# A change to a kernel

A Trainium2 kernel in raw Bass. Each change is traced through the code before it is run; then its result is given, and at the end why.

## The inputs

The reference program's inputs, by name, type and shape:

~~~text
x: float32 [16, 1024, 256]
adj: float32 [16, 1024, 1024]
L0_gnn_W1: float32 [5, 256, 512]
L0_gnn_b1: float32 [5, 512]
L0_gnn_W2: float32 [5, 512, 256]
L0_gnn_b2: float32 [5, 256]
L0_gnn_fusion_w: float32 [5]
L1_gnn_W: float32 [256, 256]
L1_gnn_bW: float32 [256]
L1_gnn_wai: float32 [1, 256]
L1_gnn_bai: float32 [1]
L1_gnn_waj: float32 [1, 256]
L1_gnn_baj: float32 [1]
L2_gnn_eps: float32 [1]
L2_gnn_W1: float32 [256, 512]
L2_gnn_b1: float32 [512]
L2_gnn_W2: float32 [512, 256]
L2_gnn_b2: float32 [256]
L3_gnn_epsilon: float32 []
L3_gnn_W1: float32 [256, 1024]
L3_gnn_b1: float32 [1024]
L3_gnn_rms_weight: float32 [1024]
L3_gnn_W2: float32 [1024, 256]
L3_gnn_b2: float32 [256]
~~~

## The kernel

This version passes the check below. Parts that the changes do not touch are left out, as marked.

~~~python
from contextlib import ExitStack
import concourse.bass as bass
from concourse import mybir
F32 = mybir.dt.float32
F32R = mybir.dt.float32r
ALU = mybir.AluOpType
ACT = mybir.ActivationFunctionType
AX = mybir.AxisListType
P = 128
GRAPHS, NODES, D = 16, 1024, 256
NT = NODES // P
DT = D // P
HALF = 512
CR = 2
HID2, HID3 = 512, 1024
HT2, HT3 = HID2 // P, HID3 // P
LN_EPS, RMS_EPS = 1e-5, 1e-6
SLOPE = 0.2
MASKED, SINK = -9.0e15, -1.0e9
L0_NODES, L0_HID = 25, 512
GROUP_RUNS = [[(0, 25)], [(0, 9)], [(0, 1), (9, 6)], [(6, 3), (12, 3)], [(3, 3), (9, 3)]]
NG = len(GROUP_RUNS)
PAD = 32
PER = P // PAD
T0 = GRAPHS // PER
def group_size(g):
    return sum(n for _, n in GROUP_RUNS[g])
def row(ap):
    return ap.rearrange("(a n) -> a n", a=1)
def adj_resnorm(nc, x, adj, L0_W1, L0_b1, L0_W2, L0_b2, L0_fusion_w, W, bW, wai, bai, waj, baj,
                eps2, L2_W1, L2_b1, L2_W2, L2_b2, eps3, L3_W1, L3_b1, rms_w, L3_W2, L3_b2, out):
    x_l0 = nc.dram_tensor("x_after_l0", (GRAPHS, L0_NODES, D), F32, kind="Internal").ap()
    with ExitStack() as ctx:
        def sb(name, shape, dt=F32, c=ctx):
            return c.enter_context(nc.sbuf_tensor(name, shape, dt))
        def sem(name):
            return ctx.enter_context(nc.semaphore(name))
# ... lines 38 to 55 left out
        banks = [ctx.enter_context(nc.psum_tensor(f"bank{i}", [P, HALF], F32)) for i in range(8)]
# ... lines 57 to 64 left out
def prologue(nc, ctx, sem, banks, ident, ones, WT_hi, WT_lo, W12_hi, W12_lo, W13_hi, W13_lo,
# ... lines 66 to 69 left out
    ROWS = T0 * P
    KH = L0_HID // P
    with ExitStack() as pro:
        def sb(name, shape, dt=F32):
            return pro.enter_context(nc.sbuf_tensor(name, shape, dt))
# ... lines 75 to 94 left out
        AT = sb("AT", [P, NG, T0, P])
        XaT = [sb(f"XaT{g}", [P, DT, GRAPHS * group_size(g)]) for g in range(NG)]
        H1 = sb("H1", [P, 2, KH, T0 * PER, PAD])
        Z = sb("Z", [P, 2, T0, D])
# ... lines 99 to 120 left out
        with nc.Block() as block:
# ... lines 122 to 146 left out
                def column(dst, src):
                    act.dma_start(dst, src).then_inc(s_cload, 16)
# ... lines 149 to 218 left out
                def step(ins):
                    steps[0] += 1
                    ins.then_inc(s_dve, 1)
                    dve.wait_ge(s_dve, steps[0])
# ... lines 223 to 260 left out
                def bank():
                    dve.wait_ge(s_mm, n[0] + 1)
                    n[0] += 1
                    return banks[(n[0] - 1) % 6]
# ... lines 265 to 301 left out
            def _(pe):
                n = [0]
                def bank():
                    if n[0] >= 6:
                        pe.wait_ge(s_ev, n[0] - 5)
                    n[0] += 1
                    return banks[(n[0] - 1) % 6]
# ... lines 309 to 374 left out
                for g in range(NG):
# ... lines 376 to 385 left out
                    for t in range(T0):
                        dst = bank()
                        nc.tensor.matmul(dst[:, 0:D], AT[:, g, t, :], Z[:, g % 2, t, :],
                                         start=True, stop=True).then_inc(s_mm, 1)
def layers(nc, sb, sem, banks, ident, ones, WT_hi, WT_lo, W12_hi, W12_lo, W13_hi, W13_lo,
           W22, W23, b12, b13, rms_col, bW_row, b22_row, b23_row, v_rows, c_cols,
# ... lines 392 to 432 left out
    s_hid_mm, s_relu = sem("hidden_bank_written"), sem("hidden2_relu")
    s_sq, s_sq_sum = sem("hidden3_squared"), sem("squares_added")
    s_rms_sum, s_ms, s_rms, s_rms_row = sem("squares_summed"), sem("mean_square"), sem("rms_factor"), sem("rms_row")
    s_scaled, s_silu = sem("hidden_scaled"), sem("hidden_silu")
    s_out, s_res = sem("out_bank_written"), sem("residual_added")
    s_stats, s_aggr, s_var, s_rstd, s_y, s_bias = ([sem(f"{n}_l{l}") for l in range(4)] for n in (
        "stats", "aggregates", "variance", "rstd", "normed", "bias_added"))
    s_x_hi, s_x_lo = sem("x_hi"), sem("x_lo")
    s_diag = sem("diagonal_added")
    s_cov = sem("bias_scaled")
    s_sums, s_ai, s_aj, s_shift = sem("attention_sums"), sem("ai_columns"), sem("aj_columns"), sem("shift_and_floor")
    s_mask, s_leaky, s_masked, s_top, s_exp = sem("mask"), sem("leaky"), sem("masked"), sem("row_tops"), sem("exps")
    s_sink_arg, s_sink, s_den0, s_rden, s_den = (sem("sink_arg"), sem("sink"), sem("den"), sem("rden"),
                                                 sem("denominators"))
    HALF_TILES = range(4)
    TURN_AT = {3: 3, 4: 4, 5: 5, 7: 6}
    USES = 2 * NT + 1
    def turn_att_use(b, k):
        return b * USES + 1 + k
    def turn_aj_use(b):
        return b * USES
    def turn_col_use(b, k):
        return b * USES + 1 + NT + k
    def hi_use(b, k, col):
        return b * 2 * NT + (NT if col else 0) + k
    def agg_count(b, layer, h):
        return b * 6 + 2 * (layer - 1) + h + 1
    def out_count(b, layer, h, j):
        return b * 12 + 4 * (layer - 1) + 2 * h + j + 1
    def hid_count(b, layer, h, m):
        return b * 24 + (h * HT2 if layer == 2 else 2 * HT2 + h * HT3) + m + 1
    def hid3_count(b, h, m):
        return b * 2 * HT3 + h * HT3 + m + 1
    def half_count(b, h):
        return b * 2 + h + 1
    def x_count(b, norm, t):
        return b * 3 * NT + norm * NT + t + 1
    def tiles(h):
        return range(4 * h, 4 * h + 4)
    with nc.Block() as block:
        @block.sync
        def _(sp):
            def load_x(b, t, buf):
                dst = x_bufs[buf][:, t, :]
                if t == 0:
                    sp.dma_start(dst[0:L0_NODES], x_l0[b]).then_inc(s_x_in[0], 16)
                    sp.dma_start(dst[L0_NODES:P], x[b, L0_NODES:P, :]).then_inc(s_x_in[0], 16)
                else:
                    sp.dma_start(dst, x[b, t * P:(t + 1) * P, :]).then_inc(s_x_in[t], 16)
            def load_row(b, t):
                sp.dma_start(att[:, t, :], adj[b, t * P:(t + 1) * P, :]).then_inc(s_att_in[t], 16)
            def store(b, t, buf):
                sp.wait_ge(s_y[3], b * NT + t + 1)
                sp.dma_start(out[b, t * P:(t + 1) * P, :], x_bufs[buf][:, t, :]).then_inc(s_stored[t], 16)
            def next_x(b, t, buf):
                sp.wait_ge(s_stored[t], (b - 1) * 16)
                load_x(b, t, buf)
            def graph(b, buf, first, last):
                if first:
                    sp.wait_ge(s_y[0], NT)
                if not first:
                    for t in tiles(0):
                        store(b - 1, t, 1 - buf)
                if not last:
                    for t in tiles(0):
                        if first:
                            load_x(b + 1, t, 1 - buf)
                        else:
                            next_x(b + 1, t, 1 - buf)
                    sp.wait_ge(s_turned[1], turn_att_use(b, NT - 1) + 1)
                    for t in range(4):
                        load_row(b + 1, t)
                if not first:
                    for t in tiles(1):
                        store(b - 1, t, 1 - buf)
                if not last:
                    for t in tiles(1):
                        if first:
                            load_x(b + 1, t, 1 - buf)
                        else:
                            next_x(b + 1, t, 1 - buf)
                if not last:
                    for k in range(4, NT):
                        load_row(b + 1, k)
            for t in range(NT):
                load_x(0, t, 0)
            for t in range(NT):
                load_row(0, t)
            graph(0, 0, True, False)
            with sp.Fori(0, GRAPHS // 2 - 1) as j:
                graph(j * 2 + 1, 1, False, False)
                graph(j * 2 + 2, 0, False, False)
            graph(GRAPHS - 1, 1, False, True)
            for t in range(NT):
                store(GRAPHS - 1, t, 1)
# ... lines 528 to 530 left out
        def _(pe):
            def turn_free(i, use):
                pe.wait_ge(s_turn_free[i], use)
            def turn_att(b, k):
                for i in range(2):
                    turn_free(i, turn_att_use(b, k))
                    if k == 0 and i == 0:
                        pe.wait_ge(s_exp, (b + 1) * NT)
                    for j in HALF_TILES:
                        mm = nc.tensor.transpose(turn_bank[i][:, j * P:(j + 1) * P],
                                                 att[:, 4 * i + j, k * P:(k + 1) * P], ident[:])
                    mm.then_inc(s_turned[i], 1)
            def turn_col(b, k):
                pe.wait_ge(s_diag, b * NT + k + 1)
                for i in range(2):
                    turn_free(i, turn_col_use(b, k))
                    for j in HALF_TILES:
                        mm = nc.tensor.transpose(turn_bank[i][:, j * P:(j + 1) * P],
                                                 adj_col[:, k % CR, 4 * i + j, :], ident[:])
                    mm.then_inc(s_turned[i], 1)
            def aj_rows(b, first):
                pe.wait_ge(s_aj, b + 1)
                for i in range(2):
                    if not first:
                        turn_free(i, turn_aj_use(b))
                    for j in HALF_TILES:
                        t = 4 * i + j
                        mm = nc.tensor.matmul(turn_bank[i][:, j * P:(j + 1) * P], aj[:, t:t + 1].to_broadcast([P, P]),
                                              ident[:], start=True, stop=True)
                    mm.then_inc(s_turned[i], 1)
            def turned(use):
                for i in range(2):
                    pe.wait_ge(s_turn_free[i], use + 1)
            def x_ready(b, layer, k):
                pe.wait_ge(s_x_lo, x_count(b, layer - 1, k))
            def agg_step(layer, k, h):
                cols = slice(h * HALF, (h + 1) * HALF)
                extra = layer == 2 and k // 4 == h
                for d in range(DT):
                    dst = agg_pair[h][d]
                    hi, lo = x_hi[:, k, d * P:(d + 1) * P], x_lo[:, k, d * P:(d + 1) * P]
                    done = k == NT - 1
                    nc.tensor.matmul(dst[:], hi, mt_hi[:, k, cols], start=k == 0, stop=False)
                    nc.tensor.matmul(dst[:], hi, mt_lo[:, k, cols], start=False, stop=False)
                    mm = nc.tensor.matmul(dst[:], lo, mt_hi[:, k, cols], start=False, stop=done and not extra)
                    if extra:
                        own = dst[:, (k % 4) * P:(k % 4 + 1) * P]
                        nc.tensor.matmul(own, hi, cI2_hi[:], start=False, stop=False)
                        nc.tensor.matmul(own, hi, cI2_lo[:], start=False, stop=False)
                        mm = nc.tensor.matmul(own, lo, cI2_hi[:], start=False, stop=done)
                if k == NT - 1:
                    mm.then_inc(s_agg, 1)
            def a_ready(b, layer, h):
                pe.wait_ge(s_a_lo, agg_count(b, layer, h))
            def out_free(b, layer, h, j):
                n = 4 * (layer - 1) + 2 * h + j
                pe.wait_ge(s_res, b * 12 + n - 1)
            def attention_out(b, h, first):
                a_ready(b, 1, h)
                for j in range(2):
                    if not (first and h == 0):
                        out_free(b, 1, h, j)
                    for t in range(2):
                        dst = out_bank[j][:, t * D:(t + 1) * D]
                        cols = slice((2 * j + t) * P, (2 * j + t + 1) * P)
                        for d in range(DT):
                            for n, (l, r) in enumerate(((a_hi, WT_hi), (a_hi, WT_lo), (a_lo, WT_hi))):
                                mm = nc.tensor.matmul(dst, l[:, d, cols], r[:, d, :], start=(d == 0 and n == 0),
                                                      stop=(d == DT - 1 and n == 2))
                    mm.then_inc(s_out, 1)
            def hidden_tile(b, layer, h, m):
                i = h * (HT2 if layer == 2 else HT3) + m
                if i >= 2:
                    if layer == 2:
                        pe.wait_ge(s_relu, b * 2 * HT2 + i - 1)
                    else:
                        pe.wait_ge(s_sq, b * 2 * HT3 + i - 1)
                w_hi, w_lo = (W12_hi, W12_lo) if layer == 2 else (W13_hi, W13_lo)
                cols = slice(m * P, (m + 1) * P)
                for d in range(DT):
                    for n, (l, r) in enumerate(((w_hi, a_hi), (w_hi, a_lo), (w_lo, a_hi))):
                        mm = nc.tensor.matmul(hid_bank[i % 2][:], l[:, d, cols], r[:, d, :], start=(d == 0 and n == 0),
                                              stop=(d == DT - 1 and n == 2))
                mm.then_inc(s_hid_mm, 1)
            def second_step(b, layer, h, m):
                W2, count = (W22, HT2) if layer == 2 else (W23, HT3)
                if m == 0:
                    for j in range(2):
                        out_free(b, layer, h, j)
                if layer == 2:
                    pe.wait_ge(s_relu, b * 2 * HT2 + h * HT2 + m + 1)
                    src = hid[:, h * HT2 + m, :]
                else:
                    pe.wait_ge(s_silu, hid3_count(b, h, m))
                    src = hid[:, m, :]
                for t in HALF_TILES:
                    mm = nc.tensor.matmul(out_bank[t // 2][:, t % 2 * D:(t % 2 + 1) * D], src[:, t * P:(t + 1) * P],
                                          W2[:, m, :], start=(m == 0 and t % 2 == 0), stop=(m == count - 1 and t % 2 == 1))
                    if m == count - 1 and t % 2 == 1:
                        mm.then_inc(s_out, 1)
            def rms_sum(b, h):
                pe.wait_ge(s_sq_sum, b * 2 * (HT3 - 1) + (h + 1) * (HT3 - 1))
                out_free(b, 3, h, 0)
                for j in HALF_TILES:
                    mm = nc.tensor.matmul(sum_bank[:, j:j + 1], sq_sum[:, j * P:(j + 1) * P], ones[:, 0:1],
                                          start=True, stop=True)
                mm.then_inc(s_rms_sum, 1)
            def rms_row(b, h):
                pe.wait_ge(s_rms, half_count(b, h))
                if h == 0:
                    a_ready(b, 3, 1)
                else:
                    pe.wait_ge(s_scaled, hid3_count(b, 0, HT3 - 1))
                for j in HALF_TILES:
                    mm = nc.tensor.matmul(row_bank[:, j * P:(j + 1) * P],
                                          rms[:, h, j:j + 1].to_broadcast([P, P]), ident[:], start=True, stop=True)
                mm.then_inc(s_rms_row, 1)
            def graph(b, first, last):
                for k in range(NT):
                    if k == 0 and not first:
                        pe.wait_ge(s_sq, b * 2 * HT3)
                    x_ready(b, 1, k)
                    turned(turn_att_use(b, k))
                    agg_step(1, k, 0)
                    if not first and k == 1:
                        rms_sum(b - 1, 1)
                    if not first and k == 3:
                        rms_row(b - 1, 1)
                if not first:
                    for m in range(HT3):
                        second_step(b - 1, 3, 1, m)
                for k in range(4):
                    agg_step(1, k, 1)
                attention_out(b, 0, first)
                agg_step(1, 4, 1)
                turn_col(b, 0)
                agg_step(1, 5, 1)
                agg_step(1, 6, 1)
                turn_col(b, 1)
                agg_step(1, 7, 1)
                turn_col(b, 2)
                attention_out(b, 1, first)
                turn_col(b, 3)
                for k in range(NT - 2):
                    turned(turn_col_use(b, k))
                    x_ready(b, 2, k)
                    for h in range(2):
                        agg_step(2, k, h)
                    if k + 4 < NT:
                        turn_col(b, k + 4)
                    elif k == 5 and not last:
                        aj_rows(b + 1, False)
                for h in range(2):
                    for k in range(NT - 2, NT):
                        turned(turn_col_use(b, k))
                        x_ready(b, 2, k)
                        agg_step(2, k, h)
                for h in range(2):
                    a_ready(b, 2, h)
                    for m in range(HT2):
                        hidden_tile(b, 2, h, m)
                    for m in range(HT2):
                        second_step(b, 2, h, m)
                for k in range(4):
                    x_ready(b, 3, k)
                    for h in range(2):
                        agg_step(3, k, h)
                for k in range(4, NT):
                    x_ready(b, 3, k)
                    agg_step(3, k, 0)
                for k in range(4, 6):
                    agg_step(3, k, 1)
                a_ready(b, 3, 0)
                for m in range(HT3):
                    hidden_tile(b, 3, 0, m)
                for k in range(6, NT):
                    agg_step(3, k, 1)
                rms_sum(b, 0)
                if not last:
                    turn_att(b + 1, 0)
                rms_row(b, 0)
                if not last:
                    turn_att(b + 1, 1)
                    turn_att(b + 1, 2)
                for m in range(HT3):
                    second_step(b, 3, 0, m)
                    hidden_tile(b, 3, 1, m)
                    if not last and m in TURN_AT:
                        turn_att(b + 1, TURN_AT[m])
                if not last:
                    turn_att(b + 1, 7)
            aj_rows(0, True)
            for k in range(NT):
                turn_att(0, k)
            graph(0, True, False)
            with pe.Fori(0, GRAPHS // 2 - 1) as j:
                graph(j * 2 + 1, False, False)
                graph(j * 2 + 2, False, False)
            graph(GRAPHS - 1, False, True)
            rms_sum(GRAPHS - 1, 1)
            rms_row(GRAPHS - 1, 1)
# ... lines 732 to 734 left out
        def _(act):
            def turn_hi(b, k, col):
                use = turn_col_use(b, k) if col else turn_att_use(b, k)
                for i in range(2):
                    act.wait_ge(s_turned[i], use + 1)
                    nc.scalar.activation(mt_hi[:, k, i * HALF:(i + 1) * HALF], turn_bank[i][:], ACT.Copy)\
                      .then_inc(s_turn_hi[i], 1)
            def load_col(b, k):
                nc.scalar.dma_start(adj_col[:, k % CR],
                                    adj[b, :, k * P:(k + 1) * P].rearrange("(t p) m -> p t m", p=P))\
                  .then_inc(s_col_in[k % CR], 16)
            def turn_col_hi(b, k, last):
                turn_hi(b, k, True)
                if k + CR < NT:
                    load_col(b, k + CR)
                elif not last:
                    load_col(b + 1, k + CR - NT)
            def cover_bias(b, t):
                if t >= 4:
                    act.wait_ge(s_bias[0], b * NT + t - 3)
                else:
                    act.wait_ge(s_den, b + 1)
                nc.scalar.activation(bias_tmp[:, t % 4, :], bW_row[:], ACT.Copy, scale=covered[:, t:t + 1])\
                  .then_inc(s_cov, 1)
            def agg_hi(b, layer, h):
                act.wait_ge(s_agg, agg_count(b, layer, h))
                if h == 1:
                    used, count = {1: (s_out, out_count(b, 1, 0, 1)), 2: (s_hid_mm, hid_count(b, 2, 0, HT2 - 1)),
                                   3: (s_hid_mm, hid_count(b, 3, 0, HT3 - 1))}[layer]
                    act.wait_ge(used, count)
                for d in range(DT):
                    ins = nc.scalar.activation(a_hi[:, d, :], agg_pair[h][d][:], ACT.Copy)
                ins.then_inc(s_a_hi, 1)
            def x_high(b, norm, t, buf):
                act.wait_ge(s_y[norm], b * NT + t + 1)
                nc.scalar.activation(x_hi[:, t, :], x_bufs[buf][:, t, :], ACT.Copy).then_inc(s_x_hi, 1)
            def exp(b, t):
                act.wait_ge(s_top, b * NT + t + 1)
                nc.scalar.activation(att[:, t, :], att[:, t, :], ACT.Exp, bias=neg_top[:, t:t + 1],
                                     accum_out=total[:, t:t + 1]).then_inc(s_exp, 1)
            def sink_exp(b):
                act.wait_ge(s_sink_arg, b + 1)
                nc.scalar.activation(sink[:], sink_arg[:], ACT.Exp).then_inc(s_sink, 1)
            def relu(b, h, m):
                act.wait_ge(s_hid_mm, hid_count(b, 2, h, m))
                nc.scalar.activation(hid[:, h * HT2 + m, :], hid_bank[m % 2][:], ACT.Relu,
                                     bias=b12[:, m:m + 1]).then_inc(s_relu, 1)
            def square(b, h, m):
                act.wait_ge(s_hid_mm, hid_count(b, 3, h, m))
                src = hid_bank[m % 2][:]
                nc.scalar.activation(hid[:, m, :], src, ACT.Identity, bias=b13[:, m:m + 1])
                if m == 0:
                    dst = sq_sum[:]
                else:
                    if m >= 3:
                        act.wait_ge(s_sq_sum, b * 2 * (HT3 - 1) + h * (HT3 - 1) + m - 2)
                    elif h == 1:
                        act.wait_ge(s_sq_sum, b * 2 * (HT3 - 1) + HT3 - 1)
                    dst = sq[:, m % 2, :]
                nc.scalar.activation(dst, src, ACT.Square, bias=b13[:, m:m + 1]).then_inc(s_sq, 1)
            def silu(b, h, m):
                act.wait_ge(s_scaled, hid3_count(b, h, m))
                h_m = hid[:, m, :]
                nc.scalar.activation(h_m, h_m, ACT.Silu).then_inc(s_silu, 1)
            def graph(b, buf, first, last):
                if not first:
                    for m in range(HT3):
                        silu(b - 1, 1, m)
                for t in tiles(0):
                    cover_bias(b, t)
                agg_hi(b, 1, 0)
                for t in tiles(1):
                    cover_bias(b, t)
                turn_col_hi(b, 0, last)
                turn_col_hi(b, 1, last)
                for t in tiles(0):
                    x_high(b, 1, t, buf)
                agg_hi(b, 1, 1)
                turn_col_hi(b, 2, last)
                turn_col_hi(b, 3, last)
                x_high(b, 1, 4, buf)
                x_high(b, 1, 5, buf)
                turn_col_hi(b, 4, last)
                x_high(b, 1, 6, buf)
                x_high(b, 1, 7, buf)
                for k in range(5, NT):
                    turn_col_hi(b, k, last)
                agg_hi(b, 2, 0)
                for m in range(HT2):
                    relu(b, 0, m)
                if not last:
                    exp(b + 1, 0)
                agg_hi(b, 2, 1)
                for m in range(HT2):
                    relu(b, 1, m)
                if not last:
                    exp(b + 1, 1)
                    exp(b + 1, 2)
                for t in tiles(0):
                    x_high(b, 2, t, buf)
                if not last:
                    exp(b + 1, 3)
                    exp(b + 1, 4)
                for t in tiles(1):
                    x_high(b, 2, t, buf)
                if not last:
                    exp(b + 1, 5)
                agg_hi(b, 3, 0)
                if not last:
                    exp(b + 1, 6)
                    exp(b + 1, 7)
                    sink_exp(b + 1)
                for m in range(HT3):
                    square(b, 0, m)
                agg_hi(b, 3, 1)
                if not last:
                    turn_hi(b + 1, 0, False)
                    turn_hi(b + 1, 1, False)
                silu(b, 0, 0)
                silu(b, 0, 1)
                if not last:
                    turn_hi(b + 1, 2, False)
                for m in range(HT3):
                    if m + 2 < HT3:
                        silu(b, 0, m + 2)
                    square(b, 1, m)
                    if not last:
                        if m in TURN_AT:
                            turn_hi(b + 1, TURN_AT[m], False)
                        x_high(b + 1, 0, m, 1 - buf)
                if not last:
                    turn_hi(b + 1, 7, False)
            for k in range(CR):
                load_col(0, k)
            for t in range(NT):
                exp(0, t)
            sink_exp(0)
            for k in range(NT):
                x_high(0, 0, k, 0)
                turn_hi(0, k, False)
            graph(0, 0, True, False)
            with act.Fori(0, GRAPHS // 2 - 1) as j:
                graph(j * 2 + 1, 1, False, False)
                graph(j * 2 + 2, 0, False, False)
            graph(GRAPHS - 1, 1, False, True)
            for m in range(HT3):
                silu(GRAPHS - 1, 1, m)
        @block.gpsimd
        def _(pool):
            def rstd_of(b, norm, h):
                pool.wait_ge(s_var[norm], half_count(b, h))
                own = slice(4 * h, 4 * h + 4)
                nc.gpsimd.tensor_tensor(rstd[:, norm, own], ve[:, norm, own], neg_half[:, 0:4], ALU.pow)\
                  .then_inc(s_rstd[norm], 1)
            def x_low(b, norm, t, buf):
                pool.wait_ge(s_x_hi, x_count(b, norm, t))
                nc.gpsimd.tensor_tensor(x_lo[:, t, :], x_bufs[buf][:, t, :], x_hi[:, t, :].bitcast(F32),
                                        ALU.subtract).then_inc(s_x_lo, 1)
            def add_bias(b, norm, t, buf):
                own = x_bufs[buf][:, t, :]
                bias = (b22_row if norm == 1 else b23_row)[:]
                nc.gpsimd.tensor_tensor(own, own, bias, ALU.add).then_inc(s_bias[norm], 1)
            def add_covered_bias(b, t, buf):
                own = x_bufs[buf][:, t, :]
                pool.wait_ge(s_cov, b * NT + t + 1)
                nc.gpsimd.tensor_tensor(own, own, bias_tmp[:, t % 4, :], ALU.add).then_inc(s_bias[0], 1)
            def diagonal(b, k):
                uses = len(range(k % CR, NT, CR))
                pool.wait_ge(s_col_in[k % CR], b * 16 * uses + 16 * (k // CR + 1))
                own = adj_col[:, k % CR, k, :]
                nc.gpsimd.tensor_tensor(own, own, cI3[:], ALU.add).then_inc(s_diag, 1)
            def rms_of(b, h):
                pool.wait_ge(s_ms, half_count(b, h))
                nc.gpsimd.tensor_tensor(rms[:, h, :], ms[:, h, :], neg_half[:, 0:4], ALU.pow).then_inc(s_rms, 1)
            def graph(b, buf, first, last):
                if not first:
                    rms_of(b - 1, 1)
                    rstd_of(b - 1, 3, 0)
                diagonal(b, 0)
                diagonal(b, 1)
                for t in range(NT):
                    add_covered_bias(b, t, buf)
                if not last:
                    rstd_of(b + 1, 0, 0)
                if not first:
                    rstd_of(b - 1, 3, 1)
                rstd_of(b, 1, 0)
                diagonal(b, 2)
                for t in tiles(0):
                    x_low(b, 1, t, buf)
                diagonal(b, 3)
                rstd_of(b, 1, 1)
                for t in tiles(1):
                    x_low(b, 1, t, buf)
                    diagonal(b, t)
                    if t == 5 and not last:
                        rstd_of(b + 1, 0, 1)
                for t in range(NT):
                    add_bias(b, 1, t, buf)
                rstd_of(b, 2, 0)
                for t in tiles(0):
                    x_low(b, 2, t, buf)
                    add_bias(b, 2, t, buf)
                rstd_of(b, 2, 1)
                for t in tiles(1):
                    x_low(b, 2, t, buf)
                for t in tiles(1):
                    add_bias(b, 2, t, buf)
                rms_of(b, 0)
                if not last:
                    for t in range(NT):
                        x_low(b + 1, 0, t, 1 - buf)
            for h in range(2):
                rstd_of(0, 0, h)
            for t in range(NT):
                x_low(0, 0, t, 0)
            graph(0, 0, True, False)
            with pool.Fori(0, GRAPHS // 2 - 1) as j:
                graph(j * 2 + 1, 1, False, False)
                graph(j * 2 + 2, 0, False, False)
            graph(GRAPHS - 1, 1, False, True)
            rms_of(GRAPHS - 1, 1)
            rstd_of(GRAPHS - 1, 3, 0)
            rstd_of(GRAPHS - 1, 3, 1)
        @block.vector
        def _(dve):
            def hold(place):
                nc.vector.tensor_copy(held[:, place:place + 1], ones[:, 0:1])
            def turn_lo(b, k, col):
                use = hi_use(b, k, col)
                for i in range(2):
                    dve.wait_ge(s_turn_hi[i], use + 1)
                    cols = slice(i * HALF, (i + 1) * HALF)
                    nc.vector.tensor_tensor(mt_lo[:, k, cols], turn_bank[i][:], mt_hi[:, k, cols].bitcast(F32),
                                            ALU.subtract).then_inc(s_turn_free[i], 1)
            def aj_copy(b):
                for i in range(2):
                    dve.wait_ge(s_turned[i], turn_aj_use(b) + 1)
                    cols = slice(i * HALF, (i + 1) * HALF)
                    nc.vector.tensor_copy(aj_row[:, cols], turn_bank[i][:])
                    nc.vector.tensor_scalar(aj_row2[:, cols], turn_bank[i][:], SLOPE, None, ALU.mult)\
                      .then_inc(s_turn_free[i], 1)
            def agg_lo(b, layer, h):
                dve.wait_ge(s_a_hi, agg_count(b, layer, h))
                for d in range(DT):
                    ins = nc.vector.tensor_tensor(a_lo[:, d, :], agg_pair[h][d][:], a_hi[:, d, :].bitcast(F32),
                                                  ALU.subtract)
                ins.then_inc(s_a_lo, 1)
            def residual(b, layer, h, buf):
                x_res = x_bufs[buf]
                for j in range(2):
                    t = 4 * h + 2 * j
                    dve.wait_ge(s_out, out_count(b, layer, h, j))
                    dve.wait_ge(s_bias[layer - 1], b * NT + t + 2)
                    if layer == 1:
                        for i in range(2):
                            ins = nc.vector.scalar_tensor_tensor(
                                out=x_res[:, t + i, :], in0=out_bank[j][:, i * D:(i + 1) * D],
                                scalar=rden[:, t + i:t + i + 1], in1=x_res[:, t + i, :], op0=ALU.mult, op1=ALU.add)
                    else:
                        own = x_res[:, t:t + 2, :].rearrange("p t n -> p (t n)")
                        ins = nc.vector.tensor_tensor(own, out_bank[j][:], own, ALU.add)
                    ins.then_inc(s_res, 1)
            def statistics(b, layer, h, buf):
                mv, stats = mvs[layer], stat0 if layer == 0 else stat
                if layer == 0:
                    for t in tiles(h):
                        dve.wait_ge(s_x_in[t], b * (32 if t == 0 else 16) + (32 if t == 0 else 16))
                else:
                    dve.wait_ge(s_res, out_count(b, layer, h, 1))
                for t in tiles(h):
                    ins = nc.vector.bn_stats(stats[:, t % 4, :], x_bufs[buf][:, t, :])
                ins.then_inc(s_stats[layer], 1)
                dve.wait_ge(s_stats[layer], half_count(b, h))
                hold(2 * layer + h)
                for t in tiles(h):
                    ins = nc.vector.bn_aggr(mv[:, t, :], stats[:, t % 4, :])
                ins.then_inc(s_aggr[layer], 1)
                dve.wait_ge(s_aggr[layer], half_count(b, h))
                own = slice(4 * h, 4 * h + 4)
                nc.vector.tensor_scalar(ve[:, layer, own], mv[:, own, 1], LN_EPS, None, ALU.add).then_inc(s_var[layer], 1)
            def normalize(b, layer, h, buf):
                mv = mvs[layer]
                dve.wait_ge(s_rstd[layer], half_count(b, h))
                for t in tiles(h):
                    own = x_bufs[buf][:, t, :]
                    nc.vector.tensor_scalar(own, own, mv[:, t, 0:1], rstd[:, layer, t:t + 1],
                                            ALU.subtract, ALU.mult).then_inc(s_y[layer], 1)
            def attention_sums(b, ts, buf):
                for t in ts:
                    dve.wait_ge(s_y[0], b * NT + t + 1)
                    for n, q in enumerate((qi, qj)):
                        nc.vector.scalar_tensor_tensor(
                            out=prod, in0=x_bufs[buf][:, t, :], scalar=1.0, in1=v_rows[:, n, :],
                            op0=ALU.mult, op1=ALU.mult, accum_out=q[:, t:t + 1]).then_inc(s_sums, 1)
                        dve.wait_ge(s_sums, b * 2 * NT + 2 * t + n + 1)
            def attention_columns(b):
                nc.vector.tensor_scalar(aj[:], qj[:], c_cols[:, 1:2], None, ALU.add).then_inc(s_aj, 1)
                nc.vector.tensor_scalar(ai[:], qi[:], c_cols[:, 0:1], None, ALU.add).then_inc(s_ai, 1)
                dve.wait_ge(s_ai, b + 1)
                nc.vector.tensor_scalar(shift[:], ai[:], SLOPE - 1.0, None, ALU.mult)
                nc.vector.tensor_scalar(floor[:], ai[:], -1.0, SINK, ALU.mult, ALU.add).then_inc(s_shift, 1)
            def scores(b, t):
                dve.wait_ge(s_att_in[t], (b + 1) * 16)
                own = att[:, t, :]
                if t == 0:
                    dve.wait_ge(s_shift, b + 1)
                    for i in range(2):
                        dve.wait_ge(s_turn_free[i], turn_aj_use(b) + 1)
                if t > 0:
                    dve.wait_ge(s_masked, b * NT + t)
                nc.vector.tensor_scalar(neg_mask[:], own, 0.0, MASKED, ALU.is_le, ALU.mult).then_inc(s_mask, 1)
                dve.wait_ge(s_mask, b * NT + t + 1)
                nc.vector.scalar_tensor_tensor(out=own, in0=aj_row2[:], scalar=shift[:, t:t + 1],
                                               in1=aj_row[:], op0=ALU.add, op1=ALU.max).then_inc(s_leaky, 1)
                dve.wait_ge(s_leaky, b * NT + t + 1)
                if t == 0:
                    hold(8)
                else:
                    negated_top(b, t - 1)
                nc.vector.tensor_tensor_reduce(out=own, in0=own, in1=neg_mask[:], scale=1.0, scalar=-3.0e38,
                                               op0=ALU.add, op1=ALU.max, accum_out=top[:, t:t + 1]).then_inc(s_masked, 1)
                if t == NT - 1:
                    negated_top(b, t)
            def negated_top(b, t):
                dve.wait_ge(s_masked, b * NT + t + 1)
                nc.vector.tensor_scalar(neg_top[:, t:t + 1], top[:, t:t + 1], floor[:, t:t + 1], -1.0,
                                        ALU.max, ALU.mult).then_inc(s_top, 1)
            def denominators(b):
                dve.wait_ge(s_top, (b + 1) * NT)
                nc.vector.tensor_tensor(sink_arg[:], floor[:], neg_top[:], ALU.add).then_inc(s_sink_arg, 1)
                dve.wait_ge(s_exp, (b + 1) * NT)
                dve.wait_ge(s_sink, b + 1)
                nc.vector.tensor_tensor(den[:], total[:], sink[:], ALU.add).then_inc(s_den0, 1)
                dve.wait_ge(s_den0, b + 1)
                nc.vector.reciprocal(rden[:], den[:]).then_inc(s_rden, 1)
                dve.wait_ge(s_rden, b + 1)
                nc.vector.tensor_tensor(covered[:], total[:], rden[:], ALU.mult).then_inc(s_den, 1)
            def add_square(b, h, m):
                n = b * 2 * (HT3 - 1) + h * (HT3 - 1) + m
                dve.wait_ge(s_sq, hid3_count(b, h, m))
                if m >= 2:
                    dve.wait_ge(s_sq_sum, n - 1)
                nc.vector.tensor_tensor(sq_sum[:], sq_sum[:], sq[:, m % 2, :], ALU.add).then_inc(s_sq_sum, 1)
            def mean_square(b, h):
                dve.wait_ge(s_rms_sum, half_count(b, h))
                nc.vector.tensor_scalar(ms[:, h, :], sum_bank[:, 0:4], 1.0 / HID3, RMS_EPS, ALU.mult, ALU.add)\
                  .then_inc(s_ms, 1)
            def scale_hidden(b, h, m):
                if m == 0:
                    dve.wait_ge(s_rms_row, half_count(b, h))
                h_m = hid[:, m, :]
                nc.vector.scalar_tensor_tensor(out=h_m, in0=h_m, scalar=rms_col[:, m:m + 1], in1=row_bank[:],
                                               op0=ALU.mult, op1=ALU.mult).then_inc(s_scaled, 1)
            def graph(b, buf, first, last):
                if not first:
                    residual(b - 1, 3, 0, 1 - buf)
                    mean_square(b - 1, 1)
                    statistics(b - 1, 3, 0, 1 - buf)
                    for m in range(4):
                        scale_hidden(b - 1, 1, m)
                    normalize(b - 1, 3, 0, 1 - buf)
                    for m in range(4, HT3):
                        scale_hidden(b - 1, 1, m)
                agg_lo(b, 1, 0)
                if not last:
                    statistics(b + 1, 0, 0, 1 - buf)
                    normalize(b + 1, 0, 0, 1 - buf)
                if not first:
                    residual(b - 1, 3, 1, 1 - buf)
                    statistics(b - 1, 3, 1, 1 - buf)
                if not last:
                    attention_sums(b + 1, range(2), 1 - buf)
                if not first:
                    normalize(b - 1, 3, 1, 1 - buf)
                residual(b, 1, 0, buf)
                statistics(b, 1, 0, buf)
                turn_lo(b, 0, True)
                normalize(b, 1, 0, buf)
                turn_lo(b, 1, True)
                agg_lo(b, 1, 1)
                turn_lo(b, 2, True)
                residual(b, 1, 1, buf)
                statistics(b, 1, 1, buf)
                turn_lo(b, 3, True)
                if not last:
                    attention_sums(b + 1, range(2, 4), 1 - buf)
                normalize(b, 1, 1, buf)
                if not last:
                    statistics(b + 1, 0, 1, 1 - buf)
                turn_lo(b, 4, True)
                turn_lo(b, 5, True)
                if not last:
                    normalize(b + 1, 0, 1, 1 - buf)
                turn_lo(b, 6, True)
                if not last:
                    attention_sums(b + 1, tiles(1), 1 - buf)
                    attention_columns(b + 1)
                turn_lo(b, 7, True)
                if not last:
                    aj_copy(b + 1)
                    scores(b + 1, 0)
                agg_lo(b, 2, 0)
                if not last:
                    scores(b + 1, 1)
                agg_lo(b, 2, 1)
                if not last:
                    scores(b + 1, 2)
                    scores(b + 1, 3)
                residual(b, 2, 0, buf)
                statistics(b, 2, 0, buf)
                normalize(b, 2, 0, buf)
                if not last:
                    scores(b + 1, 4)
                residual(b, 2, 1, buf)
                statistics(b, 2, 1, buf)
                normalize(b, 2, 1, buf)
                if not last:
                    scores(b + 1, 5)
                    scores(b + 1, 6)
                agg_lo(b, 3, 0)
                if not last:
                    scores(b + 1, 7)
                    denominators(b + 1)
                for m in range(1, HT3):
                    add_square(b, 0, m)
                mean_square(b, 0)
                agg_lo(b, 3, 1)
                if not last:
                    turn_lo(b + 1, 0, False)
                scale_hidden(b, 0, 0)
                scale_hidden(b, 0, 1)
                if not last:
                    turn_lo(b + 1, 1, False)
                scale_hidden(b, 0, 2)
                if not last:
                    turn_lo(b + 1, 2, False)
                for m in range(HT3):
                    if m + 3 < HT3:
                        scale_hidden(b, 0, m + 3)
                    if m >= 1:
                        add_square(b, 1, m)
                    if not last and m in TURN_AT:
                        turn_lo(b + 1, TURN_AT[m], False)
                if not last:
                    turn_lo(b + 1, 7, False)
            for h in range(2):
                statistics(0, 0, h, 0)
            for h in range(2):
                normalize(0, 0, h, 0)
            for h in range(2):
                attention_sums(0, tiles(h), 0)
            attention_columns(0)
            aj_copy(0)
            for t in range(NT):
                scores(0, t)
            denominators(0)
            for k in range(NT):
                turn_lo(0, k, False)
            graph(0, 0, True, False)
            with dve.Fori(0, GRAPHS // 2 - 1) as j:
                graph(j * 2 + 1, 1, False, False)
                graph(j * 2 + 2, 0, False, False)
            graph(GRAPHS - 1, 1, False, True)
            residual(GRAPHS - 1, 3, 0, 1)
            mean_square(GRAPHS - 1, 1)
            statistics(GRAPHS - 1, 3, 0, 1)
            normalize(GRAPHS - 1, 3, 0, 1)
            for m in range(HT3):
                scale_hidden(GRAPHS - 1, 1, m)
            residual(GRAPHS - 1, 3, 1, 1)
            statistics(GRAPHS - 1, 3, 1, 1)
            normalize(GRAPHS - 1, 3, 1, 1)
_INS = ['x', 'adj', 'L0_gnn_W1', 'L0_gnn_b1', 'L0_gnn_W2', 'L0_gnn_b2', 'L0_gnn_fusion_w', 'L1_gnn_W',
# ... lines 1209 to 1211 left out
def kernel(**inputs):
# ... lines 1213 to 1218 left out
    for name in _INS:
# ... lines 1220 to 1223 left out
        args.append(nc.dram_tensor(f"in_{name}", a.shape, _mybir.dt.from_np(a.dtype), kind="ExternalInput").ap())
    out = nc.dram_tensor("out", (GRAPHS, NODES, D), F32, kind="ExternalOutput").ap()
# ... lines 1226 to 1229 left out
~~~

## The check

Each version is built for the chip and then run in the instruction-level simulator with its race detector on. The run must end, and the outputs must be finite and agree with the reference within bounds. A version can fail by a data race, a semaphore race, a deadlock, NaN or inf, wrong values, a read of memory that it has not written, or a refusal by the build. The simulator fills memory that was never written with NaN and refuses most reads of bytes that still belong to an earlier tile.

## Change 1, to the kernel above

~~~diff
--- before.py
+++ after.py
@@ -445,7 +445,7 @@
     s_sink_arg, s_sink, s_den0, s_rden, s_den = (sem("sink_arg"), sem("sink"), sem("den"), sem("rden"),
                                                  sem("denominators"))
     HALF_TILES = range(4)
-    TURN_AT = {3: 3, 4: 4, 5: 5, 7: 6}
+    TURN_AT = {2: 4, 4: 5, 6: 6}
     USES = 2 * NT + 1
     def turn_att_use(b, k):
         return b * USES + 1 + k
@@ -563,10 +563,12 @@
                     pe.wait_ge(s_turn_free[i], use + 1)
             def x_ready(b, layer, k):
                 pe.wait_ge(s_x_lo, x_count(b, layer - 1, k))
-            def agg_step(layer, k, h):
+            def agg_step(layer, k, h, second_bank=None):
                 cols = slice(h * HALF, (h + 1) * HALF)
                 extra = layer == 2 and k // 4 == h
                 for d in range(DT):
+                    if second_bank:
+                        pe.wait_ge(second_bank[0], second_bank[1] - 1 + d)
                     dst = agg_pair[h][d]
                     hi, lo = x_hi[:, k, d * P:(d + 1) * P], x_lo[:, k, d * P:(d + 1) * P]
                     done = k == NT - 1
@@ -647,11 +649,9 @@
                 mm.then_inc(s_rms_row, 1)
             def graph(b, first, last):
                 for k in range(NT):
-                    if k == 0 and not first:
-                        pe.wait_ge(s_sq, b * 2 * HT3)
                     x_ready(b, 1, k)
                     turned(turn_att_use(b, k))
-                    agg_step(1, k, 0)
+                    agg_step(1, k, 0, None if first or k else (s_sq, b * 2 * HT3))
                     if not first and k == 1:
                         rms_sum(b - 1, 1)
                     if not first and k == 3:
@@ -659,23 +659,19 @@
                 if not first:
                     for m in range(HT3):
                         second_step(b - 1, 3, 1, m)
-                for k in range(4):
+                for k in range(NT):
                     agg_step(1, k, 1)
-                attention_out(b, 0, first)
-                agg_step(1, 4, 1)
-                turn_col(b, 0)
-                agg_step(1, 5, 1)
-                agg_step(1, 6, 1)
-                turn_col(b, 1)
-                agg_step(1, 7, 1)
-                turn_col(b, 2)
-                attention_out(b, 1, first)
-                turn_col(b, 3)
+                    if k % 2 == 1:
+                        turn_col(b, k // 2)
+                    if k == 3:
+                        attention_out(b, 0, first)
                 for k in range(NT - 2):
                     turned(turn_col_use(b, k))
                     x_ready(b, 2, k)
                     for h in range(2):
                         agg_step(2, k, h)
+                        if k == 0 and h == 0:
+                            attention_out(b, 1, first)
                     if k + 4 < NT:
                         turn_col(b, k + 4)
                     elif k == 5 and not last:
@@ -700,18 +696,21 @@
                     agg_step(3, k, 0)
                 for k in range(4, 6):
                     agg_step(3, k, 1)
+                if not last:
+                    turn_att(b + 1, 0)
                 a_ready(b, 3, 0)
                 for m in range(HT3):
                     hidden_tile(b, 3, 0, m)
+                    if not last and m == 4:
+                        turn_att(b + 1, 1)
                 for k in range(6, NT):
                     agg_step(3, k, 1)
                 rms_sum(b, 0)
                 if not last:
-                    turn_att(b + 1, 0)
+                    turn_att(b + 1, 2)
                 rms_row(b, 0)
                 if not last:
-                    turn_att(b + 1, 1)
-                    turn_att(b + 1, 2)
+                    turn_att(b + 1, 3)
                 for m in range(HT3):
                     second_step(b, 3, 0, m)
                     hidden_tile(b, 3, 1, m)
@@ -825,35 +824,35 @@
                 if not last:
                     exp(b + 1, 0)
                 agg_hi(b, 2, 1)
+                if not last:
+                    for t in range(1, 4):
+                        exp(b + 1, t)
                 for m in range(HT2):
                     relu(b, 1, m)
-                if not last:
-                    exp(b + 1, 1)
-                    exp(b + 1, 2)
                 for t in tiles(0):
                     x_high(b, 2, t, buf)
                 if not last:
-                    exp(b + 1, 3)
                     exp(b + 1, 4)
                 for t in tiles(1):
                     x_high(b, 2, t, buf)
                 if not last:
-                    exp(b + 1, 5)
+                    for t in range(5, NT):
+                        exp(b + 1, t)
+                    sink_exp(b + 1)
                 agg_hi(b, 3, 0)
                 if not last:
-                    exp(b + 1, 6)
-                    exp(b + 1, 7)
-                    sink_exp(b + 1)
+                    turn_hi(b + 1, 0, False)
                 for m in range(HT3):
                     square(b, 0, m)
+                    if not last and m == 4:
+                        turn_hi(b + 1, 1, False)
                 agg_hi(b, 3, 1)
                 if not last:
-                    turn_hi(b + 1, 0, False)
-                    turn_hi(b + 1, 1, False)
+                    turn_hi(b + 1, 2, False)
                 silu(b, 0, 0)
                 silu(b, 0, 1)
                 if not last:
-                    turn_hi(b + 1, 2, False)
+                    turn_hi(b + 1, 3, False)
                 for m in range(HT3):
                     if m + 2 < HT3:
                         silu(b, 0, m + 2)
@@ -1103,26 +1102,26 @@
                 if not first:
                     residual(b - 1, 3, 1, 1 - buf)
                     statistics(b - 1, 3, 1, 1 - buf)
+                turn_lo(b, 0, True)
                 if not last:
                     attention_sums(b + 1, range(2), 1 - buf)
                 if not first:
                     normalize(b - 1, 3, 1, 1 - buf)
+                turn_lo(b, 1, True)
                 residual(b, 1, 0, buf)
                 statistics(b, 1, 0, buf)
-                turn_lo(b, 0, True)
+                turn_lo(b, 2, True)
                 normalize(b, 1, 0, buf)
-                turn_lo(b, 1, True)
                 agg_lo(b, 1, 1)
-                turn_lo(b, 2, True)
+                turn_lo(b, 3, True)
+                if not last:
+                    attention_sums(b + 1, range(2, 4), 1 - buf)
                 residual(b, 1, 1, buf)
                 statistics(b, 1, 1, buf)
-                turn_lo(b, 3, True)
-                if not last:
-                    attention_sums(b + 1, range(2, 4), 1 - buf)
+                turn_lo(b, 4, True)
                 normalize(b, 1, 1, buf)
                 if not last:
                     statistics(b + 1, 0, 1, 1 - buf)
-                turn_lo(b, 4, True)
                 turn_lo(b, 5, True)
                 if not last:
                     normalize(b + 1, 0, 1, 1 - buf)
@@ -1136,39 +1135,38 @@
                     scores(b + 1, 0)
                 agg_lo(b, 2, 0)
                 if not last:
-                    scores(b + 1, 1)
+                    for t in range(1, 4):
+                        scores(b + 1, t)
                 agg_lo(b, 2, 1)
                 if not last:
-                    scores(b + 1, 2)
-                    scores(b + 1, 3)
+                    scores(b + 1, 4)
                 residual(b, 2, 0, buf)
                 statistics(b, 2, 0, buf)
                 normalize(b, 2, 0, buf)
                 if not last:
-                    scores(b + 1, 4)
+                    scores(b + 1, 5)
                 residual(b, 2, 1, buf)
                 statistics(b, 2, 1, buf)
                 normalize(b, 2, 1, buf)
                 if not last:
-                    scores(b + 1, 5)
                     scores(b + 1, 6)
-                agg_lo(b, 3, 0)
-                if not last:
                     scores(b + 1, 7)
                     denominators(b + 1)
+                agg_lo(b, 3, 0)
+                if not last:
+                    turn_lo(b + 1, 0, False)
                 for m in range(1, HT3):
                     add_square(b, 0, m)
+                    if not last and m == 4:
+                        turn_lo(b + 1, 1, False)
                 mean_square(b, 0)
                 agg_lo(b, 3, 1)
                 if not last:
-                    turn_lo(b + 1, 0, False)
-                scale_hidden(b, 0, 0)
-                scale_hidden(b, 0, 1)
-                if not last:
-                    turn_lo(b + 1, 1, False)
-                scale_hidden(b, 0, 2)
-                if not last:
                     turn_lo(b + 1, 2, False)
+                for m in range(3):
+                    scale_hidden(b, 0, m)
+                if not last:
+                    turn_lo(b + 1, 3, False)
                 for m in range(HT3):
                     if m + 3 < HT3:
                         scale_hidden(b, 0, m + 3)
~~~

### Trace

**Step 1. The hunks in order.**
- `TURN_AT` becomes {2:4, 4:5, 6:6}. It places transposes of `att` (PE), `turn_hi` (ACT) and `turn_lo` (DVE).
- `agg_step` gets `second_bank`: a wait per `d` on `s_sq`, before writing `agg_pair[h][d]`.
- PE `graph` head: the single `s_sq` wait moves into `agg_step(1, 0, 0)`, split into count-1 and count.
- PE layer 1, second half: `turn_col(b, 0..3)` now follow k = 1, 3, 5, 7. `attention_out(b, 0)` follows k = 3, and `attention_out(b, 1)` sits inside layer 2 at k = 0, after h = 0.
- PE layer 3: `turn_att(b+1, 0..3)` come earlier (turn banks, `att`).
- ACT: `exp` calls regrouped; `turn_hi(b+1, 0..3)` earlier (`mt_hi`).
- DVE first part: `turn_lo(b, 0..4, True)` move ahead of other work (`mt_lo`, `s_turn_free`).
- DVE second part: `scores`, `denominators` and `turn_lo(b+1, 0..3, False)` earlier.

**Step 2. Turn order across engines.** The uses are b*17 for aj, then 1..8 for att and 9..16 for col. PE after the change issues att 0, att 1 (m == 4), 2, 3, then 4, 5, 6 at m = 2, 4, 6, then 7. ACT and DVE list the same order. The columns run 0, 1, 2, 3, then `turn_col(b, k + 4)`. `turn_att_use` and `turn_col_use` therefore stay monotone on all three engines, and the counts match.

**Step 3. Does early `turn_col` or `turn_att` let `mt_hi[:, k]` be overwritten under a reader?** `turn_col(b, 0)` follows `agg_step(1, 1, 1)`, and the last layer 1 reader of slice 0 is `agg_step(1, 0, 1)`. `turn_col(b, 3)` follows k = 7. ACT writes only after `act.wait_ge(s_turned[i], use + 1)`. The Trainium skill's TensorE page says matmuls complete in program order, so that wait covers the readers. For `turn_att(b+1, 0)`, slice 0 was last read in the layer 3 loop over k = 0..3, which runs both h values. Slice 1 is the same. Slices 2 and 3 are written after `agg_hi(b, 3, 1)`, which waits for the whole aggregation. No reader is left exposed.

**Step 4. Accumulator banks.** `agg_step(2, 0, 0)` restarts `agg_pair[0]` after `attention_out(b, 0)` waited in `a_ready(b, 1, 0)`. `agg_step(2, 0, 1)` restarts `agg_pair[1]` after `attention_out(b, 1)`, whose `a_ready(b, 1, 1)` covers both the ACT and the DVE read. `a_hi` for layer 2 is written after `s_agg` for (2, 0), issued at k = 7, later than `attention_out(b, 1)`.

The split `s_sq` wait is right if `agg_pair[0][d]` and `hid_bank[d]` coincide. Their definitions are left out, so that point stays open; graph 0 does not use it (`first` gives None).

**Step 5. Do the queues still progress in graph 0, layer 1?** The prologue of `layers` leaves `s_turn_hi[i]` = 8 (att uses) and `s_turn_free[i]` = 9.

PE: aggregations h = 0, then h = 1 k = 0, 1, then `turn_col(0, 0)`. This needs `s_diag` >= 1, and Pool's `diagonal(b, 0)` comes first in its graph. `turn_free` needs 9, which is present. `turn_col(0, 1)` at k = 3 needs `s_turn_free` >= 10, from DVE `turn_lo(0, 0, True)`.

ACT, whose lines here are untouched by the diff: `cover_bias` 0..3, `agg_hi(0, 1, 0)`, `cover_bias` 4..7, `turn_col_hi` 0, `turn_col_hi` 1, then
`for t in tiles(0): x_high(b, 1, t, buf)`, then `agg_hi(b, 1, 1)`, and only then `turn_col_hi(b, 2, last)`.

DVE: `agg_lo(0, 1, 0)`, statistics and normalize of graph 1's first half, `turn_lo(0, 0, True)` (needs `s_turn_hi` >= 9), `attention_sums(1, range(2))`, then `turn_lo(0, 1, True)` (needs >= 10). ACT supplies both. The normalize needs Pool's `rstd_of(1, 0, 0)`, which follows eight `add_covered_bias`; ACT supplies their `s_cov`. `residual(0, 1, 0)` gets `s_out` from `attention_out(0, 0)`, issued after `turn_col(0, 1)`. `statistics(0, 1, 0)` then runs.

**Step 6. The next DVE line is `turn_lo(b, 2, True)`, ahead of `normalize(b, 1, 0, buf)`. Can it be met?** It waits `dve.wait_ge(s_turn_hi[i], use + 1)` with `hi_use(0, 2, True)` = 0 + 8 + 2 = 10, so 11. Increments available are 8 from att plus 2 from columns 0 and 1, giving 10. The eleventh comes from ACT's `turn_hi(0, 2, True)`.

ACT stands before it at `x_high(0, 1, 0, 0)`, which has `act.wait_ge(s_y[norm], b * NT + t + 1)`, so `s_y[1]` >= 1. The only increment of `s_y[1]` is in `normalize(b, 1, h, buf)` on DVE, and the first such call is `normalize(0, 1, 0, 0)`, placed after the waiting `turn_lo`. DVE waits for ACT and ACT waits for DVE.

In the old order DVE ran `turn_lo(0)`, `normalize(b, 1, 0)`, `turn_lo(1)`, `agg_lo(b, 1, 1)`, `turn_lo(2)`, which matched ACT's order.

**Step 7. Could another queue break the cycle?** `s_turn_hi` is incremented only in ACT's `turn_hi`. `s_y[1]` is not incremented by Pool or PE. Each queue executes its own waits in order. The skill's overview gives each engine its own instruction stream, so neither side can step past its wait. The cycle closes on every schedule.

**Step 8. Remaining places, briefly.** `turn_col(b, 2)` at k = 5 needs `diagonal(b, 2)` behind `rstd_of(b, 1, 0)`. That follows `statistics(0, 1, 0)`, which completes, so PE is not the blocker there. The regrouped `exp` calls 1..3 wait for `scores(b+1, 1..3)`. DVE now issues these before `agg_lo(b, 2, 1)`, and that in turn needs only `agg_hi(b, 2, 1)`, issued before the exps. That part would agree. `turn_lo(b+1, 1, False)` after `add_square` m == 4 matches ACT's place after `square` m == 4.

**Step 9. Weighing.** No race was found in the part of graph 0 that runs before the stall; the bank question of step 4 concerns graphs after the first. The certain and first fault is the cycle DVE `turn_lo(0, 2, True)` -> ACT `turn_hi(0, 2, True)` behind `x_high(0, 1, 0)` -> DVE `normalize(0, 1, 0)`. The forecast is a deadlock in the first graph.

Verdict before the run: it deadlocks (chance of passing: 2 in 100).

### Result

The version deadlocked.

~~~text
DeadlockException: Deadlock detected!
simulate(): machine quiescent with 33 timeline(s) still parked — deadlock:
  core 0 I-10120: parked on SemWait { wait: SyncWait { sync_type: semaphore, id: 184, ant_name: Some("normed_l3"), wait_mode: sem_ge_reg, wait_value: None, wait_reg: Some("SP_tmp_923") }, receive_overhead_ns: 0 }
  core 0 I-1576: parked on SemWait { wait: SyncWait { sync_type: semaphore, id: 191, ant_name: Some("diagonal_added"), wait_mode: sem_ge_imm, wait_value: Some(4), wait_reg: None }, receive_overhead_ns: 12 }
  core 0 I-5692: parked on SemWait { wait: SyncWait { sync_type: semaphore, id: 182, ant_name: Some("normed_l1"), wait_mode: sem_ge_imm, wait_value: Some(1), wait_reg: None }, receive_overhead_ns: 8 }
  core 0 I-7242: parked on SemWait { wait: SyncWait { sync_type: semaphore, id: 189, ant_name: Some("x_hi"), wait_mode: sem_ge_imm, wait_value: Some(9), wait_reg: None }, receive_overhead_ns: 35 }
[cut]
~~~

## Trying a fix

Step 6 found it: ACT parks on `normed_l1` >= 1, Pool on `x_hi` >= 9, PE on `diagonal_added` >= 4; DVE's line is cut. The same slip sits at `turn_lo(b, 4, True)`. ACT and Pool must follow DVE's new order, which keeps the change.

~~~diff
--- before.py
+++ after.py
@@ -807,12 +807,12 @@
                 turn_col_hi(b, 0, last)
                 turn_col_hi(b, 1, last)
+                turn_col_hi(b, 2, last)
                 for t in tiles(0):
                     x_high(b, 1, t, buf)
                 agg_hi(b, 1, 1)
-                turn_col_hi(b, 2, last)
                 turn_col_hi(b, 3, last)
+                turn_col_hi(b, 4, last)
                 x_high(b, 1, 4, buf)
                 x_high(b, 1, 5, buf)
-                turn_col_hi(b, 4, last)
                 x_high(b, 1, 6, buf)
                 x_high(b, 1, 7, buf)
@@ -925,6 +925,6 @@
                 rstd_of(b, 1, 1)
                 for t in tiles(1):
+                    diagonal(b, t)
                     x_low(b, 1, t, buf)
-                    diagonal(b, t)
                     if t == 5 and not last:
                         rstd_of(b + 1, 0, 1)
~~~

Column 2 now needs only `statistics(b, 1, 0)` through `diagonal(b, 2)`, so `turn_lo(b, 2, True)` completes before `normalize(b, 1, 0)`. Column 4 needs `statistics(b, 1, 1)` and `diagonal(b, 4)`, now ahead of `x_low(b, 1, 4)`. `load_col` still follows the transposes of its slot, and `diagonal(b, 7)` waits only for column 5's turn. All counts stay. The main risk is the split `s_sq` wait, which rests on left-out bank definitions; a pass is likely. Chance of passing: 86 in 100.

The patched version passed the check.

The run passes, so both cycles are open; neither hunk was tested alone, and the patched version was not run on a chip. It cures the fault and keeps DVE's order. "ACT and Pool must follow" is too strong: by the code, moving two DVE calls back would do. "needs only `statistics(b, 1, 0)`" leaves out `turn_lo(b, 1, True)` and column 2's load. "waits only for column 5's turn" is loose too: `diagonal(b, 7)` waits for column 7's load, which ACT issues behind column 5's `turn_hi`, and stands behind the earlier calls in Pool's queue. Given up: `x_low(b, 1, 4)` to `x_low(b, 1, 7)` wait for their column's load. By the code only column 4 needs the swap; for columns 5 to 7 no cycle asks for it, because their `turn_lo` calls stand behind `normalize(b, 1, 1, buf)`.

## Why change 1 failed

The deciding rule is in the code: each queue meets its waits in order, so linked calls on two engines need orders that fit together. Before the change, DVE's `normalize` for a half stood ahead of each `turn_lo` whose `turn_hi` ACT kept behind that half's `x_high`. The same rule covers column 4, where Pool joins. With one instruction stream per engine, as the Trainium skill's page "Trainium Architecture — The Big Picture" has it, a chip would hang too.

The trace in hindsight. The forecast was right, and by the true cause; steps 6 and 7 decided it and hold. One detail of step 8 is false: the `exp` calls 1..3 wait for `s_top`, and `negated_top(b, t)` runs inside `scores(b, t + 1)`, so they need `scores(b+1, 2..4)`, and `scores(b+1, 4)` stands after `agg_lo(b, 2, 1)`. Its conclusion still holds, because `agg_lo(b, 2, 1)` waits for `agg_hi(b, 2, 1)`, which ACT issues before these exps. Step 8 surveyed the remaining places but did not take up `turn_lo(b, 4, True)` before `normalize(b, 1, 1, buf)`, a second cycle across DVE, ACT and Pool that a repair also had to open. No run showed that cycle by itself; it is read from the code. Step 4 left the split wait open, because the bank definitions are left out. The patched version keeps the split `s_sq` wait, so the simulator found no fault in that split; its pass settles nothing about the chip.

To carry over. When semaphore-linked work is moved on one engine, compare its new place with the order on each partner engine, and after finding one cycle repeat the comparison for every other moved call.
